# A change to a kernel

A Trainium2 kernel in raw Bass. Each change is traced through the code before it is run; then its result is given, and at the end why.

## The inputs

From the reference program:

~~~python
kernel_name = 'mk_sandwich_d1_jaxref_r8_7156fe'
_drawn_inputs = setup_inputs
def setup_inputs(seed: int=0):
    np.random.seed(seed)
    _w = jnp.asarray
    def _L0_attn_setup():
        import jax, jax.numpy as jnp
        import numpy as np
        N_EMBD = 128
        N_HEAD = 16
        HEAD_SIZE = 64
        LN_EPS = 0.001
        key = jax.random.key(seed)
        ks = jax.random.split(key, 7)
        B, S, D, H, E = (4, 256, N_EMBD, N_HEAD, HEAD_SIZE)
        x = jax.random.normal(ks[0], (B, S, D), dtype=jnp.float32)
        scale = 1.0 / np.sqrt(D)
        Wq = jax.random.normal(ks[1], (H, D, E), dtype=jnp.float32) * scale
        Wk = jax.random.normal(ks[2], (H, D, E), dtype=jnp.float32) * scale
        Wv = jax.random.normal(ks[3], (H, D, E), dtype=jnp.float32) * scale
        Wo = jax.random.normal(ks[4], (H * E, D), dtype=jnp.float32) * scale
        gamma = jnp.ones((D,), dtype=jnp.float32)
        beta = jnp.zeros((D,), dtype=jnp.float32)
        return {'x': x, 'Wq': Wq, 'Wk': Wk, 'Wv': Wv, 'Wo': Wo, 'gamma': gamma, 'beta': beta}
    _L0_attn_in = _L0_attn_setup()
    def _L0_ffn_setup():
        import jax, jax.numpy as jnp
        import numpy as np
        S, B, H, F, E, K = (256, 4, 128, 512, 8, 2)
        key = jax.random.key(seed)
        k1, k2, k3, k4 = jax.random.split(key, 4)
        scale_h = 1.0 / np.sqrt(H)
        scale_f = 1.0 / np.sqrt(F)
        return {'x': jax.random.normal(k1, (S, B, H), dtype=jnp.float32), 'router_w': jax.random.normal(k2, (H, E), dtype=jnp.float32) * scale_h, 'w1': jax.random.normal(k3, (E, H, F), dtype=jnp.float32) * scale_h, 'w2': jax.random.normal(k4, (E, F, H), dtype=jnp.float32) * scale_f}
    _L0_ffn_in = _L0_ffn_setup()
    _d = {'L0_attn_x': _L0_attn_in['x'], 'L0_attn_Wq': _L0_attn_in['Wq'], 'L0_attn_Wk': _L0_attn_in['Wk'], 'L0_attn_Wv': _L0_attn_in['Wv'], 'L0_attn_Wo': _L0_attn_in['Wo'], 'L0_attn_gamma': _L0_attn_in['gamma'], 'L0_attn_beta': _L0_attn_in['beta'], 'L0_ffn_router_w': _L0_ffn_in['router_w'], 'L0_ffn_w1': _L0_ffn_in['w1'], 'L0_ffn_w2': _L0_ffn_in['w2']}
    _x0 = _d['L0_attn_x']
    _d['L0_attn_x'] = jax.random.normal(jax.random.fold_in(jax.random.key(seed), 1), (16, 256, 128), dtype=_x0.dtype)
    del _x0
    return _d
def setup_inputs(seed=0):
    import zlib
    import numpy as np
    out = dict(_drawn_inputs(seed))
    spreads = {'L0_attn_gamma': (1.0, 0.2), 'L0_attn_beta': (0.0, 0.1)}
    factors = {}
    for name, (base, spread) in spreads.items():
        noise = np.random.default_rng([zlib.crc32(name.encode()), seed]).standard_normal(out[name].shape)
        drawn = base * np.exp(spread * noise) if base else spread * noise
        out[name] = jnp.asarray(drawn.astype(out[name].dtype))
    for name, factor in factors.items():
        out[name] = (out[name] * factor).astype(out[name].dtype)
    return out
~~~

## The kernel

This version passes the check below. Parts that the changes do not touch are left out, as marked.

~~~python
from contextlib import ExitStack
import concourse.bass as bass
from concourse import mybir
ALU = mybir.AluOpType
ACT = mybir.ActivationFunctionType
F32 = mybir.dt.float32
F32R = mybir.dt.float32r
BF16 = mybir.dt.bfloat16
U32 = mybir.dt.uint32
I32 = mybir.dt.int32
AX_X = mybir.AxisListType.X
P = 128
LN_EPS = 1e-5
ATT_EPS = 1e-3
MASKED = -3.0e38
def sandwich_kernel(nc, x, wq, wk, wv, wo, gamma, beta, router_w, w1, w2, out):
    B, S, D = x.shape
    H, _, E = wq.shape
    NE, _, F = w1.shape
    T = S // P
    NP = H // 2
    NF = F // P
    NT = B * T
    GT = 4
    NG = NT // GT
    N = NT * P
    K = 2
    CAP = N + P
    TILES = K * NT + NE
    RING = 8
    REC = D + 4
    C_ID, C_GATE = D, D + 1
    SPARE = NE + TILES - K * NT
    assert (D, E, T, NP, F) == (P, P // 2, 2, 8, 512) and NT % GT == 0 and TILES % RING == 0
    x_tiles = x.rearrange("b (t p) d -> b p t d", p=P)
    sent = nc.dram_tensor("sent_rows", ((NE + 1) * CAP, REC), F32, kind="Internal").ap()
    back = nc.dram_tensor("expert_rows", (K * N + SPARE * P, D), F32, kind="Internal").ap()
    back_groups = back[0:K * N, :].rearrange("(r g k p) d -> r g p k d", r=K, k=GT, p=P)
    out_groups = out.rearrange("b (t p) d -> p (b t) d", p=P).rearrange("p (g k) d -> g p k d", k=GT)
    with ExitStack() as ctx:
        def sb(name, shape, dt=F32):
            return ctx.enter_context(nc.sbuf_tensor(name, shape, dt))
        def bank(name):
            return ctx.enter_context(nc.psum_tensor(name, [P, 512], F32))
        sems = {}
        def sem(name):
            if name not in sems:
                sems[name] = ctx.enter_context(nc.semaphore(name))
            return sems[name]
# ... lines 50 to 99 left out
        xf = sb("xf", [P, T, D])
# ... lines 101 to 113 left out
        before = sb("before", [P, 2 * T * NE])
# ... lines 115 to 123 left out
        ones_bf = sb("ones_bf", [P, P], BF16)
        pad_rec = sb("pad_rec", [P, SPARE, REC])
        tile_no = sb("tile_no", [1, TILES])
        ones_row = sb("ones_row", [1, NE])
        cnt_f = sb("cnt_f", [1, NE])
        cnt_i = sb("cnt_i", [1, NE], I32)
        n_tiles = sb("n_tiles", [1, NE])
        ends = sb("ends", [1, NE])
        over, over_n = (prob[0:1, i].rearrange("a h c -> a (h c)")[:, 0:TILES * NE]
                        .rearrange("a (n e) -> a n e", e=NE) for i in range(2))
        tile_e = sb("tile_e", [1, TILES])
        tile_s = sb("tile_s", [1, TILES])
        tile_r = sb("tile_r", [1, TILES])
        expert_of = sb("expert_of", [1, TILES + RING], I32)
        row_of = sb("row_of", [1, TILES], I32)
        pad_row = sb("pad_row", [1, NE], I32)
        got = sb("got", [P, RING, REC])
        gT_hi = sb("gT_hi", [P, 2, P], F32R)
        gT_lo = sb("gT_lo", [P, 2, P], F32R)
        hid = sb("hid", [P, 2, F])
        hidT = sb("hidT", [P, F])
        yo = v_sb[:].rearrange("p t c -> p (t c)")[:, 0:RING * D].rearrange("p (k d) -> p k d", k=RING)
        zz = w1_in[:].rearrange("p e f -> p (e f)").rearrange("p (s r k d) -> p s r k d", s=4, r=K, k=GT)
        y_out = sb("y_out", [P, 2, GT, D])
        S1 = [bank("S1a"), bank("S1b")]
        S0, PT0, PT1, O, M, A = (bank(n) for n in ("S0", "PT0", "PT1", "O", "M", "A"))
        y_mm, y_sb = sem("y_mm"), sem("y_sb")
        s1_mm, s0_mm = sem("s1_mm"), sem("s0_mm")
        mx1, mx0, ex1, ex0 = sem("mx1"), sem("mx0"), sem("ex1"), sem("ex0")
        rc, nrm = sem("rc"), sem("nrm")
        t0_mm, t1_mm = sem("t0_mm"), sem("t1_mm")
        pt0_sb, pt1_sb = sem("pt0_sb"), sem("pt1_sb")
        pv_mm, o_sb = sem("pv_mm"), sem("o_sb")
        got_ld = [sem(f"got_ld{k}") for k in range(RING)]
        back_st = [sem(f"back_st{k}") for k in range(RING)]
        zz_ld = [sem(f"zz_ld{k}") for k in range(4)]
        out_st = [sem(f"out_st{k}") for k in range(2)]
        v_mm, v_done = sem("v_mm"), sem("v_done")
        block = ctx.enter_context(nc.Block())
        LAG = 2
        def over_batches(body):
            def run(eng):
                for b in range(LAG + 1):
                    body(b)
                with eng.Fori(LAG + 1, B - 1) as b:
                    body(b)
                for b in range(B - 1, B + LAG):
                    body(b)
            return run
        def there(b, back=0):
            return not isinstance(b, int) or 0 <= b - back < B
        def at(b, n, size):
            return slice(b * n, b * n + size) if isinstance(b, int) else bass.ds(b * n, size)
        @block.sync
        def _(sp):
# ... lines 179 to 190 left out
            sp.dma_start(w1_in[:], w1.rearrange("e d f -> d e f")).then_inc(sem("w1_ld"), 16)
            for e in range(NE):
                sp.dma_start(w2_sb[:, e], w2[e].rearrange("(c p) d -> p c d", p=P)).then_inc(sem("ffn_ld"), 16)
            sp.wait_ge(sem("pad_ok"), 1)
            sp.dma_start(sent[NE * CAP:NE * CAP + (SPARE - NE) * P, :].rearrange("(k p) c -> p k c", p=P),
                         pad_rec[:, NE:, :]).then_inc(sem("spare_st"), 16)
            def batch(b):
                if there(b, -1) and there(b):
                    sp.wait_ge(sem("xn_done"), b + 1)
                    sp.dma_start(x_in[:], x_tiles[b + 1]).then_inc(sem("x_in_ld"), 16)
                if there(b, 1):
                    if there(b, 2):
                        sp.wait_ge(sem("x1_done"), b - 1)
                    sp.dma_start(x_res[:], x_tiles[b - 1]).then_inc(sem("x_res_ld"), 16)
            over_batches(batch)(sp)
            sp.wait_ge(sem("pads_known"), 1)
            sp.wait_ge(sem("sent_st"), 16 * K * NT)
            for e in range(NE):
                row = sp.value_load(pad_row[0:1, e:e + 1], min_val=0, max_val=NE * CAP - P)
                sp.dma_start(sent[bass.ds(row, P), :], pad_rec[:, e, :]).then_inc(sem("pad_st"), 16)
            sp.wait_ge(sem("pad_st"), 16 * NE)
            sp.wait_ge(sem("spare_st"), 16)
            sp.wait_ge(sem("table_ok"), 1)
            def load_tiles(it, first):
                for k in range(RING):
                    if not first:
                        sp.wait_ge(back_st[k], 16 * it)
                    row = sp.value_load(row_of[0:1, at(it * RING + k, 1, 1)], min_val=0,
                                        max_val=NE * CAP + (SPARE - NE) * P)
                    sp.dma_start(got[:, k, :], sent[bass.ds(row, P), :]).then_inc(got_ld[k], 16)
            load_tiles(0, True)
            with sp.Fori(1, TILES // RING) as it:
                load_tiles(it, False)
            for k in range(RING):
                sp.wait_ge(back_st[k], 16 * (TILES // RING))
            def load_results(g):
                for r in range(K):
                    sp.dma_start(zz[:, g % 4, r], back_groups[r, g]).then_inc(zz_ld[g % 4], 16)
            for g in range(4):
                load_results(g)
            for g in range(NG):
                sp.wait_ge(sem("y_out_done"), g + 1)
                if g + 4 < NG:
                    load_results(g + 4)
                sp.dma_start(out_groups[g], y_out[:, g % 2]).then_inc(out_st[g % 2], 16)
# ... lines 236 to 238 left out
        def _(pe):
            mm = nc.tensor.matmul
            pe.wait_ge(sem("ident_ok"), 1)
            pe.wait_ge(sem("wqk_ld"), 32)
            for n, (src, banks) in enumerate(((wq_in, (S1[0], S1[1])), (wk_in, (S0, PT0)))):
                for c in range(NP):
                    last = nc.tensor.transpose(banks[c // 4][:, (c % 4) * P:(c % 4 + 1) * P],
# ... lines 246 to 248 left out
            for h in range(H):
                r = E * (h % 2)
                last = mm((PT1, O, M, A)[h % 2 * 2 + h // 8][:, (h // 2 % 4) * P:(h // 2 % 4 + 1) * P],
                          wqT[r:r + E, h // 2, :], wkT[r:r + E, h // 2, :], start=True, stop=True)
            last.then_inc(sem("m_mm"), 1)
            def product3(dst, a_hi, a_lo, b_hi, b_lo, start=True):
                mm(dst, a_hi, b_hi, start=start, stop=False, skip_group_check=True)
                mm(dst, a_hi, b_lo, start=False, stop=False, skip_group_check=True)
                return mm(dst, a_lo, b_hi, start=False, stop=True, skip_group_check=True)
            def x_transpose(b):
                pe.wait_ge(sem("xn_done"), b + 1)
                for t in range(T):
                    last = nc.tensor.transpose(M[:, t * P:(t + 1) * P], xn[:, t, :], ident[:])
                last.then_inc(sem("xt_mm"), 1)
            def y_proj(c):
                for k in range(2):
                    h = 2 * c + k
                    last = product3(M[:, k * S:(k + 1) * S], m_hi[:, h, :], m_lo[:, h, :],
                                    xt_hi[:], xt_lo[:], start=(k == 0))
                last.then_inc(y_mm, 1)
            def v_proj(t, half_of_heads):
                cols = slice(half_of_heads * 512, half_of_heads * 512 + 512)
                ts = slice(t * P, (t + 1) * P)
                product3(M[:, :], xt_hi[:, ts], xt_lo[:, ts], wv_hi[:, cols], wv_lo[:, cols]).then_inc(v_mm, 1)
            def scores(c):
                bk = S1[c % 2]
                for k in range(2):
                    mm(bk[:, k * S:(k + 1) * S], yq[:, k, P:S], xt[:], start=(k == 0), stop=False,
                       skip_group_check=True)
                for k in range(2):
                    last = mm(bk[:, k * S + P:(k + 1) * S], ident_bf[:], mask[:], start=False, stop=True,
                              skip_group_check=True)
                last.then_inc(s1_mm, 1)
            def scores0():
                for k in range(2):
                    mm(S0[:, k * P:(k + 1) * P], yq[:, k, 0:P], xt[:, 0:P], start=(k == 0), stop=False,
                       skip_group_check=True)
                for k in range(2):
                    last = mm(S0[:, k * P:(k + 1) * P], ident_bf[:], mask[:], start=False, stop=True,
                              skip_group_check=True)
                last.then_inc(s0_mm, 1)
            def pv(c):
                for t, src, cols in ((0, pT0, slice(0, S)), (1, pT1, slice(P, S))):
                    for k in range(2):
                        h = 2 * c + k
                        last = mm(O[k * E:(k + 1) * E, cols], v_sb[:, t, h * E:(h + 1) * E], src[:, k, :],
                                  start=(t == 0), stop=(t == 1), skip_group_check=True)
                last.then_inc(pv_mm, 1)
            def w_o(c):
                for t in range(T):
                    last = mm(A[:, t * D:(t + 1) * D], hT[:, t * P:(t + 1) * P], wo_sb[:, c, :],
                              start=(c == 0 and t == 0), stop=(c == NP - 1), skip_group_check=True)
                if c == NP - 1:
                    last.then_inc(sem("wo_mm"), 1)
            def p_transpose(par):
                for k in range(2):
                    nc.tensor.transpose(PT0[:, k * S:k * S + P], prob[:, par, k, 0:P], ident[:])
                    last = nc.tensor.transpose(PT0[:, k * S + P:(k + 1) * S], prob[:, par, k, P:2 * P], ident[:])
                last.then_inc(t0_mm, 1)
                for k in range(2):
                    last = nc.tensor.transpose(PT1[:, k * P:(k + 1) * P], prob[:, par, k, 2 * P:3 * P], ident[:])
                last.then_inc(t1_mm, 1)
# ... lines 311 to 327 left out
            def batch(b):
                for j in range(NP):
# ... lines 330 to 344 left out
                    if nxt2 and there(b):
                        if j in (0, 1, 2, 7) and not (first and j == 0):
                            pe.wait_ge(v_done, 4 * b + (5 if j == 7 else j + 2))
                        if j == 5 and there(b, -1):
                            pe.wait_ge(sem("xt_st"), b + 2)
# ... lines 350 to 388 left out
                    if router and j == 3:
                        pe.wait_ge(sem("xfT_sb"), b - 1)
                        for t in range(T):
                            last = mm(M[:, t * NE:(t + 1) * NE], xfT[:, t * P:(t + 1) * P], rw_sb[:],
                                      start=(t == 0), stop=True, skip_group_check=True)
                        last.then_inc(sem("logit_mm"), 1)
                    if there(b):
                        pe.wait_ge(nrm, p + 1)
                        if not (first and j == 0):
                            pe.wait_ge(pt0_sb, p)
                            pe.wait_ge(pt1_sb, p)
                    if there(b, 2) and j == 6:
                        if not there(b):
                            pe.wait_ge(pt1_sb, NP * B)
                            pe.wait_ge(sem("before_sb"), b - 2)
# ... lines 404 to 406 left out
            def rows_before(r):
                pe.wait_ge(sem("sel_ok"), r + 1)
                c = 2 * P
                groups = [(0, [(earlier, 0)]), (1, [(earlier, 1), (ones_bf, 0)]), (2, [(ones_bf, 0), (ones_bf, 1)])]
                for g, terms in groups:
                    for n, (lhs, t) in enumerate(terms):
                        last = mm(PT1[:, c + g * NE:c + (g + 1) * NE], lhs[:], sel_bf[:, t, :],
                                  start=(g == 0), stop=(n == len(terms) - 1), skip_group_check=True)
                last.then_inc(sem("before_mm"), 1)
            over_batches(batch)(pe)
            up_bank, out_bank = (S1[0], S1[1]), (O, M)
            w1h = w1_hi[:].rearrange("p e f -> p (e f)")
            w1l = w1_lo[:].rearrange("p e f -> p (e f)")
            w2f = w2_sb[:].rearrange("p e c d -> p (e c d)")
            assert F == NF * D
            pe.wait_ge(sem("w1_ok"), 1)
            pe.wait_ge(sem("ffn_ld"), 16 * (NE + 1))
            pe.wait_ge(sem("table_ok"), 1)
            def experts(it):
                return nc.values_load_multi_w_load_instructions(
                    expert_of[0:1, at(it, RING, RING + 1)], engines=[mybir.EngineType.PE], min_val=0,
                    max_val=(NE - 1) * F,
                    skip_runtime_bounds_check_because="the table's entries are clamped to the last expert")[1]
            def rows_T(n, k, it, first):
                pe.wait_ge(got_ld[k], 16 * (it + 1))
                if not first:
                    pe.wait_ge(sem("g_split"), n)
                nc.tensor.transpose(PT1[:, 0:P], got[:, k, 0:D], ident[:]).then_inc(sem("gT_mm"), 1)
            def up(n, k, e, first):
                pe.wait_ge(sem("g_split"), n + 1)
                if not first:
                    pe.wait_ge(sem("gelu"), n - 1)
                c = bass.ds(e, F)
                product3(up_bank[k % 2][:, :], gT_hi[:, k % 2, :], gT_lo[:, k % 2, :], w1h[:, c], w1l[:, c])\
                    .then_inc(sem("up_mm"), 1)
            def hidden_T(n, k, first):
                pe.wait_ge(sem("gelu"), n + 1)
                if not first:
                    pe.wait_ge(sem("hidT_sb"), n)
                for c in range(NF):
                    last = nc.tensor.transpose(PT0[:, c * P:(c + 1) * P], hid[:, k % 2, c * P:(c + 1) * P], ident[:])
                last.then_inc(sem("hidT_mm"), 1)
            def down(n, k, e, first):
                pe.wait_ge(sem("hidT_sb"), n + 1)
                if not first:
                    pe.wait_ge(sem("yo_done"), n - 1)
                w2_e = w2f[:, bass.ds(e, F)]
                for c in range(NF):
                    last = mm(out_bank[k % 2][:, 0:D], hidT[:, c * P:(c + 1) * P], w2_e[:, c * D:(c + 1) * D], start=(c == 0), stop=(c == NF - 1))
                last.then_inc(sem("out_mm"), 1)
            rows_T(0, 0, 0, True)
            rows_T(1, 1, 0, False)
            up(0, 0, experts(0)[0], True)
            def ring(it, first, last):
                e = experts(it)
                for k in range(RING):
                    n = it * RING + k
                    hidden_T(n, k, first and k == 0)
                    if not (last and k >= RING - 2):
                        rows_T(n + 2, (k + 2) % RING, it + (k + 2) // RING, False)
                    if not (last and k == RING - 1):
                        up(n + 1, (k + 1) % RING, e[k + 1], first and k == 0)
                    down(n, k, e[k], first and k < 2)
            ring(0, True, False)
            with pe.Fori(1, TILES // RING - 1) as it:
                ring(it, False, False)
            ring(TILES // RING - 1, False, True)
        @block.vector
        def _(dve):
            v = nc.vector
            def stats(kind, src, tiles, done):
                for t in range(tiles):
                    last = v.bn_stats(stat[kind][:, t, :], src[:, t, :])
                return last
            def moments(kind, tiles):
                for t in range(tiles):
                    last = v.bn_aggr(mv[kind][:, t, :], stat[kind][:, t, :])
                return last
            def normalise(kind, dst, src, tiles):
                for t in range(tiles):
                    last = v.tensor_scalar(dst[:, t, :], src[:, t, :], mv[kind][:, t, 0:1], rstd[kind][:, t:t + 1],
                                           ALU.subtract, ALU.mult)
                return last
            def layer_stats(kind, src, tiles, n):
                stats(kind, src, tiles, n)
                dve.drain()
                moments(kind, tiles).then_inc(sem(f"mv_{kind}"), 1)
            dve.wait_ge(sem("x_in_ld"), 16)
            layer_stats("x", x_in, T, 1)
            dve.wait_ge(sem("wT_mm"), 2)
            v.tensor_copy(wkT[:, 0:4, :], S0[:].rearrange("p (c d) -> p c d", c=4))
            v.tensor_copy(wkT[:, 4:8, :], PT0[:].rearrange("p (c d) -> p c d", c=4)).then_inc(sem("wT_sb"), 1)
            dve.wait_ge(sem("rstd_x"), 1)
            normalise("x", xn, x_in, T).then_inc(sem("xn_done"), 1)
# ... lines 501 to 513 left out
            def x_split(b):
                dve.wait_ge(sem("xt_st"), b + 1)
                v.tensor_copy(xt_hi[:], xt_st[:]).then_inc(sem("xt_h"), 1)
                dve.wait_ge(sem("xt_h"), b + 1)
                v.tensor_tensor(xt_lo[:], xt_st[:], xt_hi[:].bitcast(F32), ALU.subtract).then_inc(sem("xt_split"), 1)
            def maxima(p, par):
                dve.wait_ge(s1_mm, p + 1)
                v.tensor_reduce(nmax[:, par, 0:2], S1[par][:].rearrange("p (k t) -> p k t", k=2), AX_X, ALU.max,
                                negate=True).then_inc(mx1, 1)
                dve.wait_ge(s0_mm, p + 1)
                v.tensor_reduce(nmax[:, par, 2:4], S0[:, 0:2 * P].rearrange("p (k t) -> p k t", k=2), AX_X, ALU.max,
                                negate=True).then_inc(mx0, 1)
            x_split(0)
            dve.wait_ge(sem("xt_split"), 1)
            v.tensor_copy(xt[:], xt_st[:]).then_inc(sem("xt_ok"), 1)
            maxima(0, 0)
            def batch(b):
                for j in range(NP):
                    p = NP * b + j
                    par = j % 2
                    if there(b):
# ... lines 535 to 537 left out
                        for k in range(2):
                            v.tensor_scalar(prob[:, par, k, P:3 * P], prob[:, par, k, P:3 * P],
                                            rden[:, par, k:k + 1], None, ALU.mult)
                            q = v.tensor_scalar(prob[:, par, k, 0:P], prob[:, par, k, 0:P],
                                                rden[:, par, 2 + k:3 + k], None, ALU.mult)
                        q.then_inc(nrm, 1)
                        if j < NP - 1 or there(b, -1):
                            maxima(p + 1, (j + 1) % 2)
                    if there(b, 1):
# ... lines 547 to 560 left out
                        dve.wait_ge(t1_mm, p + 1)
                        v.tensor_copy(pT1[:], PT1[:, 0:2 * P].rearrange("p (k s) -> p k s", k=2)).then_inc(pt1_sb, 1)
            def over_e(a):
                return a.unsqueeze(2).broadcast_to([P, T, NE])
            def router(r, j):
                if j == 0:
                    rows = x1[:, at(r, T, T), :]
                    dve.wait_ge(sem("x1_done"), r + 1)
                    for t in range(T):
                        v.bn_stats(stat["f"][:, t, :], rows[:, t, :])
                    dve.drain()
                    moments("f", T).then_inc(sem("mv_f"), 1)
                if j == 1:
                    rows = x1[:, at(r, T, T), :]
                    dve.wait_ge(sem("rstd_f"), r + 1)
                    for t in range(T):
                        q = v.tensor_scalar(xf[:, t, :], rows[:, t, :], mv["f"][:, t, 0:1],
                                            rstd["f"][:, t:t + 1], ALU.subtract, ALU.mult)
                    q.then_inc(sem("xf_done"), 1)
                if j == 3:
                    logits = M[:, 0:T * NE].rearrange("p (t e) -> p t e", t=T)
                    dve.wait_ge(sem("logit_mm"), r + 1)
                    v.tensor_reduce(rmax[:], logits, AX_X, ALU.max)
                    dve.drain()
                    v.tensor_tensor(lg[:], logits, over_e(rmax[:]), ALU.subtract).then_inc(sem("lg_done"), 1)
                if j == 4:
                    dve.wait_ge(sem("rexp"), r + 1)
                    v.tensor_reduce(rsum[:], ex[:], AX_X, ALU.add)
                    dve.drain()
                    v.reciprocal(rrs[:], rsum[:])
                    dve.drain()
                    v.tensor_tensor(pr[:], ex[:], over_e(rrs[:]), ALU.mult)
                    dve.drain()
                    for t in range(T):
                        v.max(top[:, t, :], pr[:, t, :])
                    dve.drain()
                    for t in range(T):
                        v.max_index(topi[:, t, :], top[:, t, :], pr[:, t, :])
                    if not (isinstance(r, int) and r == 0):
                        dve.wait_ge(sem("sent_st"), 16 * K * T * r)
                    for k in range(K):
                        v.tensor_copy(rec[k][:, :, C_GATE], top[:, :, k])
                        v.tensor_copy(rec[k][:, :, C_ID].bitcast(I32), ids[:, k, :])
                if j == 5:
                    dve.drain()
                    v.tensor_copy(topf[:], topi[:])
                    v.tensor_scalar(ids[:], ids[:], float(S), None, ALU.add)
                    dve.drain()
                    for k in range(K):
# ... lines 610 to 612 left out
            def dispatch(r):
                dve.drain()
                v.tensor_tensor(place[:], before[:, 0:T * NE].rearrange("p (t e) -> p t e", t=T),
                                base[:].unsqueeze(1).broadcast_to([P, T, NE]), ALU.add)
                dve.drain()
                v.tensor_tensor(base[:], base[:], before[:, T * NE:(T + 1) * NE], ALU.add)
                for k in range(K):
                    v.tensor_tensor(picked[:, k], place[:], sel[k][:], ALU.mult)
                dve.drain()
                v.tensor_reduce(slot_f[:], picked[:], AX_X, ALU.add)
                dve.drain()
                v.tensor_copy(slot[:], slot_f[:]).then_inc(sem("slot_ok"), 1)
# ... lines 625 to 637 left out
            def tail(b, j):
                if j == 1:
                    dve.wait_ge(sem("wo_mm"), b + 1)
                    v.tensor_tensor(att[:], xn_res[:], A[:, 0:T * D].rearrange("p (t d) -> p t d", t=T), ALU.add)\
                        .then_inc(sem("att_done"), 1)
                    dve.wait_ge(sem("att_done"), b + 1)
                    layer_stats("a", att, T, b + 1)
                if j == 2:
                    dve.wait_ge(sem("rstd_a"), b + 1)
                    normalise("a", z1, att, T).then_inc(sem("z1_done"), 1)
                if j == 4:
                    dve.wait_ge(sem("z2_done"), b + 1)
                    layer_stats("z", z2, T, b + 1)
                if j == 6:
                    dve.wait_ge(sem("rstd_z"), b + 1)
                    normalise("z", z3, z2, T).then_inc(sem("z3_done"), 1)
# ... lines 654 to 656 left out
            def over_tiles(a):
                return a.unsqueeze(1).broadcast_to([1, TILES, NE])
            dve.drain()
            v.tensor_copy(pad_row[:], base[0:1, :]).then_inc(sem("pads_known"), 1)
            v.tensor_tensor(cnt_f[:], base[0:1, :], base0[0:1, :], ALU.subtract)
            dve.drain()
            v.tensor_scalar(cnt_i[:], cnt_f[:], float(P - 1), None, ALU.add)
            dve.drain()
            v.tensor_scalar(cnt_i[:], cnt_i[:], P.bit_length() - 1, None, ALU.logical_shift_right)
            dve.drain()
            v.tensor_copy(n_tiles[:], cnt_i[:])
            dve.drain()
            v.tensor_tensor_scan(ends[:], ones_row[:], n_tiles[:], 0.0, ALU.mult, ALU.add)
            dve.drain()
            v.tensor_tensor(over, over_tiles(ends[:]), tile_no[:].unsqueeze(2).broadcast_to([1, TILES, NE]),
                            ALU.is_le)
            dve.drain()
            v.tensor_reduce(tile_e[:], over, AX_X, ALU.add)
            v.tensor_tensor(over_n, over, over_tiles(n_tiles[:]), ALU.mult)
            dve.drain()
            v.tensor_reduce(tile_s[:], over_n, AX_X, ALU.add)
            v.memset(expert_of[:], 0)
            dve.drain()
            v.tensor_scalar(expert_of[:, 0:TILES], tile_e[:], float(NE - 1), float(F), ALU.min, ALU.mult)
            dve.drain()
            v.tensor_tensor(tile_s[:], tile_no[:], tile_s[:], ALU.subtract)
            v.tensor_scalar(tile_e[:], tile_e[:], float(CAP), None, ALU.mult)
            dve.drain()
            v.tensor_scalar(tile_s[:], tile_s[:], float(P), None, ALU.mult)
            dve.drain()
            v.tensor_tensor(tile_r[:], tile_s[:], tile_e[:], ALU.add)
            dve.drain()
            v.tensor_copy(row_of[:], tile_r[:]).then_inc(sem("table_ok"), 1)
            def split_rows(n, k):
                dve.wait_ge(sem("gT_mm"), n + 1)
                v.tensor_copy(gT_hi[:, k % 2, :], PT1[:, 0:P]).then_inc(sem("g_h"), 1)
                dve.wait_ge(sem("g_h"), n + 1)
                v.tensor_tensor(gT_lo[:, k % 2, :], PT1[:, 0:P], gT_hi[:, k % 2, :].bitcast(F32), ALU.subtract)\
                    .then_inc(sem("g_split"), 1)
            split_rows(0, 0)
            split_rows(1, 1)
            def ring(n0, last):
                for k in range(RING):
                    dve.wait_ge(sem("hidT_mm"), n0 + k + 1)
                    v.tensor_copy(hidT[:], PT0[:]).then_inc(sem("hidT_sb"), 1)
                    if not (last and k >= RING - 2):
                        if isinstance(n0, int) and n0 == 0 and k == 0:
                            dve.wait_ge(sem("up_mm"), 1)
                        split_rows(n0 + k + 2, k)
            ring(0, False)
            with dve.Fori(1, TILES // RING - 1) as it:
                ring(it * RING, False)
            ring(TILES - RING, True)
            for g in range(NG + 1):
                if g < NG:
                    z = zz[:, g % 4]
                    o = f"o{g % 2}"
                    dve.wait_ge(zz_ld[g % 4], 16 * K * (g // 4 + 1))
                    v.tensor_tensor(z[:, 0], z[:, 0], z[:, 1], ALU.add)
                    dve.drain()
# ... lines 717 to 724 left out
                if g >= 1:
# ... lines 726 to 729 left out
                    for t in range(GT):
                        q = v.tensor_scalar(z[:, 0, t, :], z[:, 0, t, :], mv[o][:, t, 0:1], rstd[o][:, t:t + 1],
                                            ALU.subtract, ALU.mult)
                    q.then_inc(sem("zn_done"), 1)
        @block.scalar
        def _(act):
            a = nc.scalar
            act.wait_ge(sem("wT_mm"), 1)
            a.activation(wqT[:, 0:4, :], S1[0][:].rearrange("p (c d) -> p c d", c=4), ACT.Copy)
            a.activation(wqT[:, 4:8, :], S1[1][:].rearrange("p (c d) -> p c d", c=4), ACT.Copy)\
                .then_inc(sem("wT_sb"), 1)
            def xt_copy(b):
                act.wait_ge(sem("xt_mm"), b + 1)
                a.activation(xt_st[:], M[:, 0:S], ACT.Copy).then_inc(sem("xt_st"), 1)
            def y_copy(p):
                act.wait_ge(y_mm, p + 1)
                a.activation(yq[:], M[:].rearrange("p (k s) -> p k s", k=2), ACT.Copy).then_inc(y_sb, 1)
            def exps(p, par):
                act.wait_ge(mx1, p + 1)
                for k in range(2):
                    q = a.activation(prob[:, par, k, P:3 * P], S1[par][:, k * S:(k + 1) * S], ACT.Exp,
                                     bias=nmax[:, par, k:k + 1], accum_out=den[:, par, k:k + 1])
                q.then_inc(ex1, 1)
                act.wait_ge(mx0, p + 1)
                for k in range(2):
                    q = a.activation(prob[:, par, k, 0:P], S0[:, k * P:(k + 1) * P], ACT.Exp,
                                     bias=nmax[:, par, 2 + k:3 + k], accum_out=den[:, par, 2 + k:3 + k])
                q.then_inc(ex0, 1)
            def v_copy(n, t, half_of_heads):
                act.wait_ge(v_mm, n)
                a.activation(v_sb[:, t, half_of_heads * 512:half_of_heads * 512 + 512], M[:], ACT.Copy)\
                    .then_inc(v_done, 1)
            def o_copy(p):
                act.wait_ge(pv_mm, p + 1)
                a.activation(hT[:], O[:, 0:S], ACT.Copy).then_inc(o_sb, 1)
            xt_copy(0)
            y_copy(0)
            v_copy(1, 0, 0)
            v_copy(2, 1, 0)
            act.wait_ge(s0_mm, 1)
            y_copy(1)
            exps(0, 0)
            def batch(b):
                for j in range(NP):
                    p = NP * b + j
                    first = isinstance(b, int) and b == 0
                    if there(b):
                        if j < NP - 2 or there(b, -1):
                            y_copy(p + 2)
                        if j < NP - 1 or there(b, -1):
                            if not (first and j == 0):
                                act.wait_ge(t1_mm, p)
                            exps(p + 1, (j + 1) % 2)
                    if (there(b) and not (first and j == 0)) or (j == 0 and there(b, 1)):
                        o_copy(p - 1)
                    if there(b):
                        if there(b, -1) and j == 4:
                            act.wait_ge(sem("xt_ok"), b + 1)
                            xt_copy(b + 1)
                        if j in (0, 1):
# ... lines 790 to 792 left out
                    if there(b, 2):
                        if j == 2:
                            act.wait_ge(sem("xfT_mm"), b - 1)
                            a.activation(xfT[:], M[:, 0:S], ACT.Copy).then_inc(sem("xfT_sb"), 1)
                        if j == 3:
                            act.wait_ge(sem("lg_done"), b - 1)
                            a.activation(ex[:], lg[:], ACT.Exp).then_inc(sem("rexp"), 1)
                        if j == 5:
                            if there(b, 3):
                                act.wait_ge(sem("sent_st"), 16 * K * T * (b - 2))
                            for k in range(K):
                                q = a.activation(rec[k][:, :, 0:D], xf[:], ACT.Copy)
                            q.then_inc(sem("rec_ok"), 1)
                    if there(b):
                        act.wait_ge(t0_mm, p + 1)
                        a.activation(pT0[:], PT0[:].rearrange("p (k s) -> p k s", k=2), ACT.Copy)\
                            .then_inc(pt0_sb, 1)
            over_batches(batch)(act)
            def gelu(n, k, first):
                act.wait_ge(sem("up_mm"), n + 1)
                if not first:
                    act.wait_ge(sem("hidT_mm"), n - 1)
                a.activation(hid[:, k % 2, :], S1[k % 2][:], ACT.Gelu_apprx_tanh).then_inc(sem("gelu"), 1)
            def ring(it, first, last):
                for k in range(RING):
                    n = it * RING + k
                    if not (last and k == RING - 1):
                        gelu(n + 1, (k + 1) % RING, first and k == 0)
                    act.wait_ge(sem("out_mm"), n + 1)
                    if not first:
                        act.wait_ge(back_st[k], 16 * it)
                    a.activation(yo[:, k, :], (O, M)[k % 2][:, 0:D], ACT.Copy, scale=got[:, k, C_GATE:C_GATE + 1])\
                        .then_inc(sem("yo_done"), 1)
            gelu(0, 0, True)
            ring(0, True, False)
            with act.Fori(1, TILES // RING - 1) as it:
                ring(it, False, False)
            ring(TILES // RING - 1, False, True)
        @block.gpsimd
        def _(pool):
            q = nc.gpsimd
            q.memset(ident[:], 0.0)
            q.memset(half[:], -0.5)
            q.memset(ln_eps[:], LN_EPS)
            q.memset(att_eps[:], ATT_EPS)
            q.memset(mask[:], 0.0).then_inc(sem("p_set"), 1)
            pool.wait_ge(sem("p_set"), 1)
            q.affine_select(out=ident[:], in_=ident[:], compare_op=ALU.not_equal, fill=1.0, base=0,
                            pattern=[[-1, P]], channel_multiplier=1).then_inc(sem("ident_ok"), 1)
            pool.wait_ge(sem("ident_ok"), 1)
            q.tensor_copy(ident_bf[:], ident[:])
# ... lines 844 to 847 left out
            q.memset(ones_row[:], 1.0)
            q.memset(pad_rec[:], 0.0)
            for r in rec:
                q.memset(r[:], 0.0)
            q.iota(iota_e[:], pattern=[[0, T], [1, NE]], base=0, channel_multiplier=0,
                   allow_small_or_imprecise_dtypes=True)
            q.iota(ids[:], pattern=[[N, K], [P, T]], base=0, channel_multiplier=1,
                   allow_small_or_imprecise_dtypes=True)
            q.iota(base0[:], pattern=[[CAP, NE]], base=0, channel_multiplier=0,
                   allow_small_or_imprecise_dtypes=True)
            q.iota(tile_no[:], pattern=[[1, TILES]], base=0, channel_multiplier=0,
                   allow_small_or_imprecise_dtypes=True).then_inc(sem("iota_ok"), 1)
            pool.wait_ge(sem("iota_ok"), 1)
            q.affine_select(out=earlier[:], in_=earlier[:], compare_op=ALU.is_gt, fill=0.0, base=0,
                            pattern=[[1, P]], channel_multiplier=-1).then_inc(sem("consts_ok"), 1)
            q.iota(pad_rec[:, :, C_ID].bitcast(I32), pattern=[[P, SPARE]], base=K * N, channel_multiplier=1)\
                .then_inc(sem("pad_ok"), 1)
            def inverse_root(kind, tiles, eps, n):
                pool.wait_ge(sem(f"mv_{kind}"), n)
                q.tensor_tensor(ve[kind][:, 0:tiles], mv[kind][:, 0:tiles, 1], eps[:, 0:tiles], ALU.add)\
                    .then_inc(sem(f"ve_{kind}"), 1)
                pool.wait_ge(sem(f"ve_{kind}"), n)
                q.tensor_tensor(rstd[kind][:, 0:tiles], ve[kind][:, 0:tiles], half[:, 0:tiles], ALU.pow)\
                    .then_inc(sem(f"rstd_{kind}"), 1)
# ... lines 872 to 879 left out
            def tail(b):
                inverse_root("a", T, att_eps, b + 1)
                if not (isinstance(b, int) and b == B - 1):
                    q.tensor_copy(xn_res[:], xn[:]).then_inc(sem("xn_kept"), 1)
                pool.wait_ge(sem("z1_done"), b + 1)
                q.tensor_tensor(z2[:], z1[:], gamma_t[:], ALU.mult).then_inc(sem("z_g"), 1)
                pool.wait_ge(sem("z_g"), b + 1)
                q.tensor_tensor(z2[:], z2[:], beta_t[:], ALU.add).then_inc(sem("z2_done"), 1)
            def tail_end(b):
                inverse_root("z", T, ln_eps, b + 1)
                pool.wait_ge(sem("z3_done"), b + 1)
                pool.wait_ge(sem("x_res_ld"), 16 * b + 16)
                q.tensor_tensor(x1[:, at(b, T, T), :], x_res[:], z3[:], ALU.add).then_inc(sem("x1_done"), 1)
            def send(r):
                pool.wait_ge(sem("slot_ok"), r + 1)
                pool.wait_ge(sem("rec_ok"), r + 1)
                q.sem_inc(sem("send_turn"), 1)
                for k in range(K):
                    for t in range(T):
                        q.indirect_dma_start(sent, bass.IndirectOffsetOnAxis(ap=slot[:, k, t:t + 1], axis=0),
                                             rec[k][:, t, :], None).then_inc(sem("sent_st"), 16)
            def batch(b):
                if there(b) and there(b, -1):
                    inverse_root("x", T, ln_eps, b + 2)
                if there(b, 2):
                    inverse_root("f", T, ln_eps, b - 1)
                if there(b, 1):
                    tail(b - 1)
                    tail_end(b - 1)
                if there(b, 2):
                    send(b - 2)
            over_batches(batch)(pool)
            def store(n, k):
                pool.wait_ge(sem("yo_done"), n + 1)
                q.sem_inc(sem("store_turn"), 1)
                q.indirect_dma_start(back, bass.IndirectOffsetOnAxis(ap=got[:, k, C_ID:C_ID + 1].bitcast(I32), axis=0),
                                     yo[:, k, :], None).then_inc(back_st[k], 16)
            with pool.Fori(0, TILES // RING) as it:
                for k in range(RING):
                    store(it * RING + k, k)
            for g in range(NG + 1):
                if g < NG:
                    o = f"o{g % 2}"
                    pool.wait_ge(sem("mv_o"), g + 1)
                    q.tensor_tensor(ve[o][:], mv[o][:, :, 1], ln_eps[:], ALU.add).then_inc(sem("ve_o"), 1)
# ... lines 925 to 933 left out
_INS = ["L0_attn_x", "L0_attn_Wq", "L0_attn_Wk", "L0_attn_Wv", "L0_attn_Wo", "L0_attn_gamma", "L0_attn_beta",
        "L0_ffn_router_w", "L0_ffn_w1", "L0_ffn_w2"]
def kernel(**inputs):
    import numpy as np
    import concourse.bacc as bacc
    from concourse.bass_utils import run_bass_kernel_spmd
    nc = bacc.Bacc("TRN2", target_bir_lowering=False, num_devices=1)
    arrays, args = {}, []
    for name in _INS:
        a = np.ascontiguousarray(inputs[name])
        arrays[name] = a
        args.append(nc.dram_tensor(name, a.shape, mybir.dt.from_np(a.dtype), kind="ExternalInput").ap())
    out = nc.dram_tensor("out", arrays["L0_attn_x"].shape, F32, kind="ExternalOutput").ap()
# ... lines 947 to 950 left out
~~~

## The check

Each version is built for the chip and then run in the instruction-level simulator with its race detector on. The run must end, and the outputs must be finite and agree with the reference within bounds. A version can fail by a data race, a semaphore race, a deadlock, NaN or inf, wrong values, a read of memory that it has not written, or a refusal by the build. The simulator fills memory that was never written with NaN and refuses most reads of bytes that still belong to an earlier tile. The race detector takes semaphore waits and drains, with what follows from them, as order. Queue order serves between TensorE's matmuls and transposes, except in the row-tile case below; on another engine it does not order a compute instruction's write after an earlier compute instruction's read, whatever the distance. It also counts as data races, when nothing orders them, two engines on one PSUM bank and 32-partition quadrant, reads included; two matmuls from different row tiles of one tiling mode into one bank and quadrant; and two Pool instructions in which different Q7 cores both read or both write the same 16 partitions, the cores being counted from each operand's start partition. A wait on an engine's compute instruction covers its earlier compute instructions. Most reads of SBUF or PSUM bytes last written under another tensor's name are refused, padding included.

## Change 1, to the kernel above

~~~diff
--- before.py
+++ after.py
@@ -141,7 +141,7 @@
         gT_hi = sb("gT_hi", [P, 2, P], F32R)
         gT_lo = sb("gT_lo", [P, 2, P], F32R)
         hid = sb("hid", [P, 2, F])
-        hidT = sb("hidT", [P, F])
+        hidT = sb("hidT", [P, 2, F])
         yo = v_sb[:].rearrange("p t c -> p (t c)")[:, 0:RING * D].rearrange("p (k d) -> p k d", k=RING)
         zz = w1_in[:].rearrange("p e f -> p (e f)").rearrange("p (s r k d) -> p s r k d", s=4, r=K, k=GT)
         y_out = sb("y_out", [P, 2, GT, D])
@@ -203,21 +203,25 @@
                         sp.wait_ge(sem("x1_done"), b - 1)
                     sp.dma_start(x_res[:], x_tiles[b - 1]).then_inc(sem("x_res_ld"), 16)
             over_batches(batch)(sp)
+            def table_values(row, largest, why):
+                return nc.values_load_multi_w_load_instructions(
+                    row, engines=[mybir.EngineType.SP], min_val=0, max_val=largest,
+                    skip_runtime_bounds_check_because=why)[1]
             sp.wait_ge(sem("pads_known"), 1)
+            rows = table_values(pad_row[0:1, :], NE * CAP - P, "an expert gets N rows at most, its region has CAP")
+            for e in range(NE):
+                sp.dma_start(sent[bass.ds(rows[e], P), :], pad_rec[:, e, :]).then_inc(sem("pad_st"), 16)
             sp.wait_ge(sem("sent_st"), 16 * K * NT)
-            for e in range(NE):
-                row = sp.value_load(pad_row[0:1, e:e + 1], min_val=0, max_val=NE * CAP - P)
-                sp.dma_start(sent[bass.ds(row, P), :], pad_rec[:, e, :]).then_inc(sem("pad_st"), 16)
             sp.wait_ge(sem("pad_st"), 16 * NE)
             sp.wait_ge(sem("spare_st"), 16)
             sp.wait_ge(sem("table_ok"), 1)
             def load_tiles(it, first):
+                rows = table_values(row_of[0:1, at(it, RING, RING)], NE * CAP + (SPARE - NE) * P,
+                                    "a tile's rows are in its expert's region or the spare tiles after the last")
                 for k in range(RING):
                     if not first:
                         sp.wait_ge(back_st[k], 16 * it)
-                    row = sp.value_load(row_of[0:1, at(it * RING + k, 1, 1)], min_val=0,
-                                        max_val=NE * CAP + (SPARE - NE) * P)
-                    sp.dma_start(got[:, k, :], sent[bass.ds(row, P), :]).then_inc(got_ld[k], 16)
+                    sp.dma_start(got[:, k, :], sent[bass.ds(rows[k], P), :]).then_inc(got_ld[k], 16)
             load_tiles(0, True)
             with sp.Fori(1, TILES // RING) as it:
                 load_tiles(it, False)
@@ -424,7 +428,7 @@
             pe.wait_ge(sem("table_ok"), 1)
             def experts(it):
                 return nc.values_load_multi_w_load_instructions(
-                    expert_of[0:1, at(it, RING, RING + 1)], engines=[mybir.EngineType.PE], min_val=0,
+                    expert_of[0:1, at(it, RING, RING + 2)], engines=[mybir.EngineType.PE], min_val=0,
                     max_val=(NE - 1) * F,
                     skip_runtime_bounds_check_because="the table's entries are clamped to the last expert")[1]
             def rows_T(n, k, it, first):
@@ -452,21 +456,24 @@
                     pe.wait_ge(sem("yo_done"), n - 1)
                 w2_e = w2f[:, bass.ds(e, F)]
                 for c in range(NF):
-                    last = mm(out_bank[k % 2][:, 0:D], hidT[:, c * P:(c + 1) * P], w2_e[:, c * D:(c + 1) * D], start=(c == 0), stop=(c == NF - 1))
+                    last = mm(out_bank[k % 2][:, 0:D], hidT[:, k % 2, c * P:(c + 1) * P], w2_e[:, c * D:(c + 1) * D], start=(c == 0), stop=(c == NF - 1))
                 last.then_inc(sem("out_mm"), 1)
             rows_T(0, 0, 0, True)
             rows_T(1, 1, 0, False)
-            up(0, 0, experts(0)[0], True)
+            up(0, 0, experts(0)[1], True)
             def ring(it, first, last):
                 e = experts(it)
                 for k in range(RING):
                     n = it * RING + k
                     hidden_T(n, k, first and k == 0)
+                    if not (last and k == RING - 1):
+                        up(n + 1, (k + 1) % RING, e[k + 2], first and k == 0)
                     if not (last and k >= RING - 2):
                         rows_T(n + 2, (k + 2) % RING, it + (k + 2) // RING, False)
-                    if not (last and k == RING - 1):
-                        up(n + 1, (k + 1) % RING, e[k + 1], first and k == 0)
-                    down(n, k, e[k], first and k < 2)
+                    if not (first and k == 0):
+                        down(n - 1, (k - 1) % RING, e[k], first and k <= 2)
+                if last:
+                    down(n, k, e[k + 1], False)
             ring(0, True, False)
             with pe.Fori(1, TILES // RING - 1) as it:
                 ring(it, False, False)
@@ -677,7 +684,7 @@
             v.tensor_reduce(tile_s[:], over_n, AX_X, ALU.add)
             v.memset(expert_of[:], 0)
             dve.drain()
-            v.tensor_scalar(expert_of[:, 0:TILES], tile_e[:], float(NE - 1), float(F), ALU.min, ALU.mult)
+            v.tensor_scalar(expert_of[:, 1:TILES + 1], tile_e[:], float(NE - 1), float(F), ALU.min, ALU.mult)
             dve.drain()
             v.tensor_tensor(tile_s[:], tile_no[:], tile_s[:], ALU.subtract)
             v.tensor_scalar(tile_e[:], tile_e[:], float(CAP), None, ALU.mult)
@@ -698,7 +705,9 @@
             def ring(n0, last):
                 for k in range(RING):
                     dve.wait_ge(sem("hidT_mm"), n0 + k + 1)
-                    v.tensor_copy(hidT[:], PT0[:]).then_inc(sem("hidT_sb"), 1)
+                    if not (isinstance(n0, int) and n0 == 0 and k < 2):
+                        dve.wait_ge(sem("out_mm"), n0 + k - 1)
+                    v.tensor_copy(hidT[:, k % 2, :], PT0[:]).then_inc(sem("hidT_sb"), 1)
                     if not (last and k >= RING - 2):
                         if isinstance(n0, int) and n0 == 0 and k == 0:
                             dve.wait_ge(sem("up_mm"), 1)
@@ -813,19 +822,25 @@
                 if not first:
                     act.wait_ge(sem("hidT_mm"), n - 1)
                 a.activation(hid[:, k % 2, :], S1[k % 2][:], ACT.Gelu_apprx_tanh).then_inc(sem("gelu"), 1)
+            def gated(n, k, first, it, step):
+                act.wait_ge(sem("out_mm"), n + 1)
+                if not first:
+                    act.wait_ge(back_st[k], 16 * (it if step > 0 else it - 1))
+                a.activation(yo[:, k, :], (O, M)[k % 2][:, 0:D], ACT.Copy, scale=got[:, k, C_GATE:C_GATE + 1])\
+                    .then_inc(sem("yo_done"), 1)
             def ring(it, first, last):
                 for k in range(RING):
                     n = it * RING + k
                     if not (last and k == RING - 1):
                         gelu(n + 1, (k + 1) % RING, first and k == 0)
-                    act.wait_ge(sem("out_mm"), n + 1)
-                    if not first:
-                        act.wait_ge(back_st[k], 16 * it)
-                    a.activation(yo[:, k, :], (O, M)[k % 2][:, 0:D], ACT.Copy, scale=got[:, k, C_GATE:C_GATE + 1])\
-                        .then_inc(sem("yo_done"), 1)
+                    if not (first and k == 0):
+                        gated(n - 1, (k - 1) % RING, first or (isinstance(it, int) and it == 1 and k == 0), it, k)
+                if last:
+                    gated(n, k, False, it, k + 1)
             gelu(0, 0, True)
             ring(0, True, False)
-            with act.Fori(1, TILES // RING - 1) as it:
+            ring(1, False, False)
+            with act.Fori(2, TILES // RING - 1) as it:
                 ring(it, False, False)
             ring(TILES // RING - 1, False, True)
         @block.gpsimd
@@ -906,7 +921,9 @@
                 if there(b, 1):
                     tail(b - 1)
                     tail_end(b - 1)
-                if there(b, 2):
+                if isinstance(b, int) and b == B + 1:
+                    send(b - 3)
+                if there(b, 2) and not (isinstance(b, int) and b == B):
                     send(b - 2)
             over_batches(batch)(pool)
             def store(n, k):
~~~

### Trace

**Step 1. The diff, hunk by hunk.**
- `hidT` goes from `[P, F]` to `[P, 2, F]`, which adds 2 KiB per partition.
- SP: `table_values` loads registers in bulk. The pad stores into `sent` move ahead of the `sent_st` wait, and `load_tiles` loads eight rows at once.
- PE `experts` reads RING + 2 entries instead of RING + 1.
- PE ring: `up(n+1)` moves before `rows_T(n+2)`, `down` lags by one tile, and expert indices shift by one.
- DVE: the table goes to `expert_of[:, 1:TILES + 1]`. The copy to `hidT[:, k % 2]` gains an `out_mm` wait.
- ACT: `gated` lags by one tile, and ring 1 is peeled.
- Pool: `send(14)` moves from b=16 to b=17.

**Step 2. Constants.** B=16, T=2 and NT=32 give N=4096 and CAP=4224. TILES=72, so there are nine rings, and SPARE=16. `expert_of` holds 80 entries.

**Step 3. Is the shifted expert table indexed correctly?** Tile i sits at entry i+1, and entry 0 keeps the memset zero, which `dve.drain()` separates from the table write. `e[j]` in ring it is therefore tile 8·it+j−1.
- The first `up` uses `experts(0)[1]`, tile 0.
- `up(n + 1, ..., e[k + 2])` is tile 8·it+k+1 = n+1.
- `down(n - 1, ..., e[k])` is tile n−1; at it=1, k=0 that is tile 7.
- The tail uses `e[k + 1]` with k=7, tile 71.

The last slice is 64:74, inside 80. Every consumer gets its own tile's expert.

**Step 4. Can `hidT` be overwritten while `down` reads it?** DVE at tile n writes slot n%2, last read by `down(n-2)`, whose increment brings `out_mm` to n−1. DVE waits `out_mm` for `n0 + k - 1` = n−1, skipping only n=0 and 1.
- n=2 waits for 1, which is `down(0)`, issued in PE iteration 1.
- n=8 waits for 7, `down(6)`, issued in iteration 7.
- n=71 waits for 70, `down(69)`, issued in iteration 70.

Each precedes `hidden_T(n)` in the PE queue, so the wait can be met. `down(n-1)` reads parity (k−1)%2 after `hidT_sb` reaches n, which is the copy of tile n−1.

**Step 5. Does reordering `up` lose protection on `gT_hi`/`gT_lo`?** DVE's `split_rows(n+2, k)` rewrites slot n%2, which `up(n)` reads. `up(n)` is issued in iteration n−1, before `hidden_T(n)`. DVE has waited `hidT_mm` n+1, and the Trainium skill's TensorE page says matmuls start and complete in program order. For n=0, `up(0)` also has the explicit `up_mm` wait. The slot is free.

**Step 6. PSUM banks.**
- PT0: `hidden_T(n)` waits `hidT_sb` n, the copy out of tile n−1.
- PT1: `rows_T(n+2)` waits `g_split` n+2, the end of `split_rows(n+1)`.
- S1: `up(n+1)` follows `hidden_T(n)`'s wait on `gelu` n+1, later than the reader `gelu(n-1)`.
- O/M: `down(m)` waits `yo_done` m−1, that is `gated(m-2)`. Only `down(0)` and `down(1)` skip it through `first and k <= 2`; `down(2)`, at k=3, waits for 1. Those two skips follow `hidT_sb` ← `gelu(0)` ← the earlier ACT work, and DVE's earlier reads precede its copy.

No engine pair shares a bank unordered in these lines.

**Step 7. Do the lagged PE, ACT and DVE loops deadlock?** Trip n=0: PE issues `hidden_T(0)` after `gelu(0)`, then `up(1)` (`g_split` 2 from the prologue), then `rows_T(2)`. ACT runs `gelu(1)`. DVE copies tile 0 and splits tile 2.

Middle trip n: `up(n+1)` needs `g_split` n+2, from DVE trip n−1, whose `rows_T(n+1)` was in PE trip n−1. ACT's `gelu(n+1)` needs `up_mm` n+2, issued before `down(n-1)`. `down(n-1)` needs `yo_done` n−2, from ACT trip n−2. ACT then waits `out_mm` n, supplied by that `down`.

At the end, `down(71)` needs `hidT_sb` 72 and `yo_done` 70, both reached, and the final `gated(71)` receives `out_mm` 72. The chain advances throughout.

**Step 8. ACT's ring waits.** For k>0, tile n−1 belongs to ring it, so `back_st[k-1] >= 16*it` covers the prior store of that `yo` slot. For k=0 the tile is slot 7 of ring it−1, so 16·(it−1) is right. Ring 1, k=0 is tile 7, its slot's first use, exempted by `it == 1 and k == 0`; hence the peel. The Fori covers 2..7 and ring 8 is separate: 72 tiles in all. The tail passes step=8, giving 16·8 for slot 7, the count after rings 0..7. `got`'s gate survives because its slot is reloaded only after that tile's store.

Does the lag starve loads? `rows_T(n+2)` needs the store of tile n−6, whose `down` is in trip n−5. That is met.

**Step 9. Do early pad stores race with the sends?** `pads_known` follows the last update of `base`, so `pad_row[e]` is e·CAP plus the expert's count. Sends fill rows below that, and pads fill the 128 rows from it. The count is at most N, so a pad ends within CAP. Rows are disjoint, even with the last sends in flight. SP still waits `sent_st`, `pad_st` and `spare_st` before loading from `sent`. `pad_rec` was ready at `pad_ok`.

Could an indirect send be charged with all of `sent`? The kernel's sends of one batch already run with no wait against each other, so a whole-tensor claim would flag the passing kernel; actual rows decide.

**Step 10. SP table reads.** `row_of` is read at 8·it, length 8, ending at 72. Spare tiles reach NE·CAP+7·128, inside the declared bound. The loads follow `table_ok`. int32 SBUF reads through the same helper are already used on PE. Register counts cannot be totalled here, but SP's group is eight against PE's ten.

**Step 11. The delayed `send(14)`.** Pool b=16 sends nothing. At b=17 it first does `inverse_root("f", ..., 16)`, needing `mv_f` 16 from `router(15, 0)`, which needs only `x1_done` 16 from Pool's b=16 `tail_end(15)`. Then `send(14)` issues. DVE's j=4 wait for 16·4·15=960 and ACT's j=5 wait for 960 both come after what Pool needs. `slot` and `rec` for r=14 stay intact because their rewriting for r=15 follows those waits. `send(15)` then meets `slot_ok` 16 and `rec_ok` 16. The DVE and PE calls to `dispatch` and `rows_before` are partly left out; nothing printed needs `send(14)` earlier. Total sends remain 64, so 1024 is reached.

**Step 12. Weighing.** No fault was followed to a failure. The riskiest new access is the DVE write of `hidT[:, k % 2, :]` with `down` a tile behind, closed by `dve.wait_ge(sem("out_mm"), n0 + k - 1)`. The early pad store comes next, closed by disjoint rows. Residual doubt lies in register or space budgets and in the left-out router lines. The forecast is a pass.

Verdict before the run: it passes the check (chance of passing: 85 in 100).

### Result

The version failed with a data race.

~~~text
RaceCondition: Single-core race (core 0)
WRITE(xf) without proper synchronization with prior op READ(xf) which is Activation instruction #1038, but this WRITE is only synchronized with Activation instructions through #1036.
Prior Instruction I-5381 : ACT Activation out=[dt.float32@rec1_set:[[264, 128], [132, 2], [1, 128]]] in=[dt.float32@xf_set:[[256, 128], [1, 256]], 0, 1, 0] func=ActivationFunctionType.Copy  update:S[rec_ok]++1
Current Instruction I-4315 : DVE TensorScalarPtr wait:S[rstd_f]>=16 out=[dt.float32@xf_set:[[256, 128], [1, 128]]] in=[dt.float32@x1_set+3840:[[4096, 128], [1, 128]], dt.float32@mv_f_set:[[8, 128], [1, 1]], dt.float32@rstd_f_set:[[4, 128], [1, 1]]] op0=AluOpType.subtract reverse0=False op1=AluOpType.mult reverse1=False apply_transpose=False is_tensor_scalar_addr=False is_scalar_tensor_tensor=False is_tensor_tensor_scan=False negate_second_output=False 
~~~

## Trying a fix

The message sets DVE's `xf` write, waiting `rstd_f` 16 and so `router(15, 1)`, against ACT's copy of `xf` into `rec1`, #1038; DVE is synchronized with ACT only through #1036. That copy is r=14, issued at b=16, j=5, and raises `rec_ok` to 15. Before the change, Pool's `send(14)` waited for `rec_ok` 15 at b=16, ahead of `inverse_root("f", ..., 16)` at b=17, so `rstd_f` 16 carried the order. The line excluding b == B moved that wait behind the inverse root. `sent_st` 960 comes only at j=4, too late. A repair can put `rec_ok` 15 before `xf` is rewritten. A Pool wait before this inverse root restores the chain and leaves the send delayed; other batches keep their send's wait.

~~~diff
--- before.py
+++ after.py
@@ -917,4 +917,6 @@
                 if there(b) and there(b, -1):
                     inverse_root("x", T, ln_eps, b + 2)
+                if isinstance(b, int) and b == B + 1:
+                    pool.wait_ge(sem("rec_ok"), b - 2)
                 if there(b, 2):
                     inverse_root("f", T, ln_eps, b - 1)
~~~

At b=17 the wait is for 15, reached by ACT's r=14 copy, which needs sends only through r=13, so it can be met. `rstd_f` 16 then follows both `xf` reads. The increment to 16 comes from r=15, after `rstd_f` 16, so no semaphore race arises. No space is added. Remaining risk is a fault hidden behind the first one, in the early pad stores, the bulk register loads or the lagged ring. Chance of passing: 85 in 100.

The patched version passed the check.

The run confirms that the patched version passes; it was not run on a chip. The added wait cures the fault: Pool raises `rstd_f` 16 only after ACT's r=14 reads of `xf`. It gives up the overlap of the last `inverse_root("f", ...)` with those copies and keeps `send(14)` at b=17. By the printed code, a wait for the same count on DVE, just before the `xf` write, would also serve. No run tested the change's other hunks alone.

## Why change 1 failed

The deciding rule comes from the check: only waits, drains and what follows from them order two engines. Before the change, the `rec_ok` wait inside `send` stood ahead of Pool's next `inverse_root("f", ...)`, and that order protected `xf`.

The Trainium skill's architecture page calls unsynchronised access by two engines a real hazard. On a chip, late copies could send r=15 rows under r=14 slots. DVE has much work between, so a hit looks unlikely; not run.

The trace in hindsight. Step 11 went wrong. It closed the moved `send(14)` with "`slot` and `rec` for r=14 stay intact" and "nothing printed needs `send(14)` earlier". The first is true. The second overlooks the wait inside the send, on which the `xf` write relied. The step checked the buffers that the sends read and the chance of a stall. It did not ask what Pool's waits inside `send` had passed on to later Pool increments.

The printed code shows it. `send` contains `pool.wait_ge(sem("rec_ok"), r + 1)`, and the `xf` write at j=1 has only the `rstd_f` wait in front of it. The step itself noted that `inverse_root("f", ..., 16)` now runs first and takes its input from `x1_done` 16, which does not depend on `rec_ok` 15. Its 960 wait at j=4 protects `rec` and `slot` but not `xf`. Step 12 then left the moved send out of its ranking.

To carry over. When a block of waits moves later on one engine's queue, list what this engine now does before them: its own reads and writes, and the semaphores that it raises between the old and new place. Check which of those accesses, and which buffers reused by the semaphores' waiters, relied on the moved waits.
